# A change to a kernel

A Trainium2 kernel in raw Bass. Each change is traced through the code before it is run; then its result is given, and at the end why.

## The inputs

From the reference program:

~~~python
kernel_name = 'mk_metaformer_d4_conv_nhwc384_r4_c60a18'
~~~

The reference program's inputs, by name, type and shape:

~~~text
x: float32 [16, 16, 16, 96]
L0_conv_Wqkv: float32 [96, 288]
L0_conv_bqkv: float32 [288]
L0_conv_Wm: float32 [96, 96]
L0_conv_bm: float32 [96]
L0_conv_rel_table: float32 [49, 3]
L0_ffn_W1: float32 [384, 96]
L0_ffn_b1: float32 [384]
L0_ffn_W2: float32 [96, 384]
L0_ffn_b2: float32 [96]
L1_conv_w_qkv: float32 [96, 288]
L1_conv_w_out: float32 [96, 96]
L1_conv_b_out: float32 [96]
L1_ffn_gate_w: float32 [96, 4]
L1_ffn_gate_b: float32 [4]
L1_ffn_w1: float32 [4, 96, 384]
L1_ffn_b1: float32 [4, 384]
L1_ffn_w2: float32 [4, 384, 96]
L1_ffn_b2: float32 [4, 96]
L2_conv_w_pw1: float32 [96, 192]
L2_conv_star_scale: float32 [1]
L2_conv_star_bias: float32 [1]
L2_conv_w1: float32 [2, 8, 24, 24]
L2_conv_b1: float32 [2, 8, 24]
L2_conv_w2: float32 [2, 8, 24, 24]
L2_conv_b2: float32 [2, 8, 24]
L2_conv_w_pw2: float32 [192, 96]
L2_ffn_gate_w: float32 [96, 4]
L2_ffn_gate_b: float32 [4]
L2_ffn_w1: float32 [4, 96, 384]
L2_ffn_b1: float32 [4, 384]
L2_ffn_w2: float32 [4, 384, 96]
L2_ffn_b2: float32 [4, 96]
L3_conv_pwconv1_w: float32 [96, 192]
L3_conv_act1_scale: float32 [1]
L3_conv_act1_bias: float32 [1]
L3_conv_fc1_w: float32 [96, 24]
L3_conv_mlp_scale: float32 [1]
L3_conv_mlp_bias: float32 [1]
L3_conv_fc2_w: float32 [24, 768]
L3_conv_complex_weights: float32 [14, 8, 4, 2]
L3_conv_pwconv2_w: float32 [192, 96]
L3_ffn_gate_w: float32 [96, 4]
L3_ffn_gate_b: float32 [4]
L3_ffn_w1: float32 [4, 96, 384]
L3_ffn_b1: float32 [4, 384]
L3_ffn_w2: float32 [4, 384, 96]
L3_ffn_b2: float32 [4, 96]
~~~

## The kernel

This version passes the check below. Parts that the changes do not touch are left out, as marked.

~~~python
import numpy as np
import concourse.bass as bass
from concourse import mybir
from contextlib import ExitStack
F32 = mybir.dt.float32
F32R = mybir.dt.float32r
ALU = mybir.AluOpType
ACT = mybir.ActivationFunctionType
AX = mybir.AxisListType
P = 128
IMGS, HW, C = 16, 16, 96
TOK = IMGS * HW * HW
TILES = TOK // P
GT = 4
GROUPS = TILES // GT
GTOK = GT * P
HEADS, DH = 3, 32
QSCALE = DH ** -0.5
HID, EXP = 384, 4
# ... lines 20 to 31 left out
FG = 5
# ... lines 33 to 36 left out
def program(nc, a, out):
    ctx = ExitStack()
    with ctx:
        def sb(name, shape, dt=F32):
            return ctx.enter_context(nc.sbuf_tensor(name, shape, dt))
        def sem(name):
            return ctx.enter_context(nc.semaphore(name))
        PS = ctx.enter_context(nc.psum_tensor("PS", [P, 8, 512], F32))
        def bank(i, n=512, rows=P):
            return PS[0:rows, i, 0:n]
        TB = bank(7, 512, C)
        GP = PS[:, 4, EXP * C:EXP * C + GT * 2 * EXP]
        X = sb("X", [P, TILES * C])
        ident = sb("ident", [P, P])
# ... lines 51 to 64 left out
        onesf = sb("onesf", [P, P])
# ... lines 66 to 69 left out
        BI = sb("BI", [P, HEADS, 32])
        bm0 = sb("bm0", [P, 32])
        bm1 = sb("bm1", [P, 32])
        qT = sb("qT", [P, GTOK])
        V = sb("V", [P, GT, C])
        SC = sb("SC", [P, GT * HEADS * 64])
        mx = sb("mx", [P, HEADS * GT])
        PF = sb("PF", [P, HEADS, GT, P])
        PT = sb("PT", [P, HEADS, GTOK])
        sm = sb("sm", [P, HEADS * GT])
        rc = sb("rc", [P, HEADS * GT])
        OT = sb("OT", [C + 1, GTOK])
# ... lines 82 to 88 left out
        gsum2 = sb("gsum2", [P, 8])
        sg2 = sb("sg2", [P, CH * C])
        gmean = sb("gmean", [P, 16])
# ... lines 92 to 116 left out
        H = [sb(f"H{i}", [P, CK, GTOK]) for i in range(2)]
# ... lines 118 to 137 left out
        BL, BK, BR = 8, 24, 32
# ... lines 139 to 141 left out
        hflat = [H[i][:, :, :].rearrange("p a b -> p (a b)") for i in range(2)]
        WID = (2 * P, MED)
        R, HH = ([hflat[0][:, o:o + GT * w].rearrange("p (t m) -> p t m", t=GT) for w in WID] for o in (0, 1024))
        XP = [hflat[0][:, o:o + 1152].rearrange("p (c i r n) -> p c i r n", c=2, i=2, r=2) for o in (2048, 3200)]
        O1 = hflat[0][:, 4352:4352 + 1152].rearrange("p (q n) -> p q n", q=4)
        Z = hflat[1][:, 4608:4608 + 1152].rearrange("p (c i r n) -> p c i r n", c=2, i=2, r=2)
        CL = hflat[1][:, 0:1152].rearrange("p (c n) -> p c n", c=2)
        ZX = hflat[1][:, 1152:2304].rearrange("p (c n) -> p c n", c=2)
        XF = [hflat[0][0:C, o:o + 1024].rearrange("p (c r i f) -> p c r i f", c=2, r=2, i=2) for o in (2048, 3200)]
        HA = hflat[0][:, 4352:4352 + GT * MED].rearrange("p (t m) -> p t m", t=GT)
# ... lines 152 to 162 stand in the diff
        RB = sb("RB", [112, 3, 2 * HF])
        CW = Y2[0:NF].rearrange("p t c -> p (t c)")[:, 0:8 * HF]
        CWS = sb("CWS", [P, 8 * HF], F32R)
        fc1 = sb("fc1", [C, 24])
        fc2 = sb("fc2", [24, NF * MED])
# ... lines 168 to 182 left out
        ms_p, ms_v, ones_v, split_v = (sem(n) for n in ("ms_p", "ms_v", "ones_v", "split_v"))
        bias_pe, bias_v = sem("bias_pe"), sem("bias_v")
        wt_pe, wt_v, wm_s = sem("wt_pe"), sem("wt_v"), sem("wm_s")
        st_v, ag_p, xn_p = (sem(n) for n in ("st_v", "ag_p", "xn_p"))
        tp_pe, hi_a, lo_v, xt_used = (sem(n) for n in ("tp_pe", "hi_a", "lo_v", "xt_used"))
        xu = [sem(f"x_updated{i}") for i in range(8)]
        q_pe, k_pe, q_a, k_a, v_a, s_pe, sc_r, sc_a, mx_v, sub_v, exp_a = (
            sem(n) for n in ("q_pe", "k_pe", "q_a", "k_a", "v_a", "s_pe", "sc_r", "sc_a", "mx_v", "sub_v", "exp_a"))
        ptp_pe, pt_a, pt_v, tr_v, pv_pe, sum_v, rcp_v, nrm_v, ot_a, wo_pe = (
            sem(n) for n in ("ptp_pe", "pt_a", "pt_v", "tr_v", "pv_pe", "sum_v", "rcp_v", "nrm_v", "ot_a", "wo_pe"))
        ft_pe, fh_a, fl_v, fu_pe, y1_a, ab_v, gm1_v, gm2_v, g1_pe, g2_pe = (
            sem(n) for n in ("ft_pe", "fh_a", "fl_v", "fu_pe", "y1_a", "ab_v", "gm1_v", "gm2_v", "g1_pe", "g2_pe"))
# ... lines 195 to 232 left out
        def has(g, n, least=0, most=GROUPS - 1):
            return not isinstance(g, int) or least <= g + n <= most
        HALF = (slice(0, P // 2), slice(P // 2, P))
        def after(eng, s, value):
            if not (isinstance(value, int) and value <= 0):
# ... lines 238 to 244 stand in the diff
        def moe_walk(eng, body):
            walk(eng, body, -1, 1, 4, GROUPS - 1)
        def mixer_walk(eng, body, first):
            walk(eng, body, first, 1, 4, GROUPS)
        def opening(g):
            return isinstance(g, int) and g == -1
        def closing(g, phase):
            return isinstance(g, int) and g == GROUPS - 1 and phase < 7
# ... lines 253 to 265 left out
        def _(sp):
            with nc.allow_non_contiguous_dma(reason="small weights"):
# ... lines 268 to 296 left out
                for _ in range(1):
# ... lines 298 to 303 left out
                                     a[nx + "_b2"].rearrange("e d -> (e d)").partition_broadcast(P))\
                            .then_inc(wmoe, 16)
                        sp.dma_start(M2[x][:], a[nx + "_w2"].rearrange("e (c p) d -> p (e c) d", p=P)).then_inc(wmoe, 16)
                    sp.dma_start(tie[:], a["k_tie"]).then_inc(wfft, 16)
# ... lines 308 to 314 stand in the diff
                            sp.dma_start(PWr[l][:].rearrange("i (b k) -> i b k", b=BL)[:, :, 0:BK],
                                         a[f"{nc_}_{w}"].rearrange("i (b k) -> i b k", b=BL)).then_inc(wfft, 16)
                            for b in range(4):
                                sp.dma_start(PO[l][b * BR:b * BR + BK, :, :],
# ... lines 319 to 326 left out
                    for k in range(2):
                        for r in range(2):
                            for h in range(2):
                                rows = slice(64 * h + BR * k, 64 * h + BR * k + BK)
# ... lines 331 to 336 left out
                    for k in range(2):
                        for r in range(2):
                            for o in range(2):
                                rows, cols = (slice(64 * x + BR * k, 64 * x + BR * k + BK) for x in (r, o))
# ... lines 341 to 350 left out
                sp.wait_ge(wt_v, 7)
# ... lines 352 to 365 left out
            for g in range(GROUPS):
                sp.wait_ge(xu[7], g + 1)
                sp.dma_start(out[g * GTOK:(g + 1) * GTOK, :].rearrange("(i p) c -> p i c", p=P),
                             X[:, g * GT * C:(g + 1) * GT * C].rearrange("p (i c) -> p i c", c=C)).then_inc(stored, 16)
            sp.wait_ge(stored, 16 * GROUPS)
        @block.gpsimd
        def _(pool):
            pool.memset(half[:], -0.5).then_inc(ms_p, 1)
            pool.memset(euler[:], EULER).then_inc(ms_p, 1)
            pool.memset(quarter[:], 0.25).then_inc(ms_p, 1)
            pool.wait_ge(ms_p, 3)
            def normalise(m, eps, n, have, part, x, xn, turned, done):
                def rows(v):
# ... lines 379 to 383 left out
                pool.tensor_tensor(m2[:, 0:n], stats[:, 0:n, 2], stats[:, 0:n, 5], ALU.add).then_inc(part, 1)
# ... lines 385 to 387 left out
                pool.tensor_scalar(m2[:, 0:n], m2[:, 0:n], 1.0 / C, eps, ALU.mult, ALU.add).then_inc(part, 1)
                pool.wait_ge(part, 6 * m + 2)
                pool.tensor_tensor(ve[:, 0:n], mdif[:, 0:n], quarter[:, 0:n], ALU.mult).then_inc(part, 1)
                after(pool, turned, m)
                pool.tensor_tensor(xn, x, rows(mean), ALU.subtract).then_inc(part, 1)
                pool.wait_ge(part, 6 * m + 3)
                pool.tensor_tensor(ve[:, 0:n], ve[:, 0:n], m2[:, 0:n], ALU.add).then_inc(part, 1)
# ... lines 395 to 397 left out
                pool.tensor_tensor(xn, xn, rows(rs), ALU.mult).then_inc(done, 1)
# ... lines 399 to 406 left out
            def moe(phase, k, e):
                def body(g, p):
# ... lines 409 to 411 left out
                    if has(g, 0):
                        pool.wait_ge(gate_v, NGV * b + NGV)
                        after(pool, xu[phase], g)
                        pool.tensor_tensor(GB, G[:].unsqueeze(3).to_broadcast([P, GT, EXP, C]),
                                           B2[e][:].unsqueeze(1).to_broadcast([P, GT, EXP, C]), ALU.mult).then_inc(gb_p, 1)
                        pool.wait_ge(gb_p, n + 1)
                        pool.tensor_tensor(GB[:, :, 0:2, :], GB[:, :, 0:2, :], GB[:, :, 2:4, :], ALU.add).then_inc(gb_p, 1)
                        pool.wait_ge(gb_p, n + 2)
                        pool.tensor_tensor(GB[:, :, 0, :], GB[:, :, 0, :], GB[:, :, 1, :], ALU.add).then_inc(gb_p, 1)
# ... lines 421 to 424 left out
                    if has(g, 0):
# ... lines 426 to 428 left out
                        pool.tensor_tensor(x, x, GB[:, :, 0, :], ALU.add).then_inc(xu[phase], 1)
                moe_walk(pool, body)
            def mixer2(g, p):
                if has(g, 3, 2, PREPS[4]):
                    prep(4, 3, g + 3)
                if has(g, 0):
                    after(pool, o_v, 2 * g)
                    for c in range(2):
                        pool.wait_ge(z_a, 4 * g + 2 * c + 2)
                        pool.tensor_tensor(ZX[:, c, :], Z[:, c].rearrange("p i r n -> p (i r n)"),
                                           XP[p][:, c].rearrange("p i r n -> p (i r n)"), ALU.add).then_inc(zx_p, 1)
            def mixer3(g, p):
                def sums(order):
                    for n in order:
# ... lines 443 to 446 left out
                        for r in range(2):
                            ins = pool.tensor_tensor(o[:, :, r, :], MA[:, j, r, :].rearrange("p (e n) -> p e n", e=2),
                                                     MB[:, j, 1 - r, :].rearrange("p (e n) -> p e n", e=2), ALU.add)
# ... lines 450 to 452 left out
                if has(g, 3, 2, PREPS[6]):
                    prep(6, 5, g + 3)
                if has(g, 0):
                    sums((2, 3))
# ... lines 457 to 465 stand in the diff
            pool.memset(PWr[0][:], 0.0).then_inc(ms_p, 1)
            pool.memset(PF[:], 0.0).then_inc(ms_p, 1)
            attention(0, 0)
            for q in range(FG):
                normalise(q, EPS_T, FT, fst_v, fag_p, X[:, q * FT * C:(q + 1) * FT * C], FX, ft_pe, fxn_p)
# ... lines 471 to 480 left out
        def _(act):
            with nc.allow_non_contiguous_dma(reason="small weights"):
                act.dma_start(ident[:], a["k_ident"]).then_inc(watt, 16)
                act.dma_start(raw[0:C, 0:3 * C], a["L0_conv_Wqkv"]).then_inc(watt, 16)
                act.wait_ge(ms_v, 1)
# ... lines 486 to 495 left out
            def prep_hi(m, p, ups=None):
# ... lines 497 to 501 left out
                act.activation(XH[p][0:C, :], TB, ACT.Copy).then_inc(hi_a, 1)
# ... lines 503 to 506 left out
            def attention(phase, ka):
                bs = 32 if ka == 0 else 64
                def body(g, p):
# ... lines 510 to 512 left out
                    if has(g, 0) and ka == 1:
                        after(act, pv_pe, n)
                        for h in range(HEADS):
                            act.wait_ge(ptp_pe, 3 * g + h + 1)
                            act.activation(PT[:, h, :], bank(h), ACT.Copy).then_inc(pt_a, 1)
                    if has(g, 1):
                        act.wait_ge(sub_v, n + 2)
                        act.activation(SC[:, 0:GT * HEADS * bs], SC[:, 0:GT * HEADS * bs], ACT.Exp).then_inc(exp_a, 1)
# ... lines 521 to 539 stand in the diff
            prep_hi(0, 0)
            prep_hi(1, 1)
            attention(0, 0)
            for q in range(-1, FG):
                if 0 <= q + 1 < FG:
# ... lines 545 to 552 left out
                if 0 <= q + 1 < FG:
                    for c in range(CH):
                        act.wait_ge(cl_v, 3 * (q + 1) + c + 1)
                        after(act, fd_pe, 2 * (q + 1))
                        act.activation(YH[:, c, :], Y1[(q + 1) % 2][:, c, :], ACT.Gelu, scale=qs[:, 0:1]).then_inc(ge_a, 1)
# ... lines 558 to 560 left out
            def moe(phase, k, e):
                def gelus(b, p, lo, hi):
                    for c in GELUS[lo:hi]:
                        act.wait_ge(up_pe, CK * b + c + 1)
                        after(act, dn_pe, 4 * b - 4)
                        act.activation(H[p][:, c, :], bank(UB[c]), ACT.Gelu, bias=B1[e][:, c:c + 1]).then_inc(gelu_a, 1)
# ... lines 567 to 589 left out
            def mix_relu(kc, k, g):
# ... lines 591 to 594 left out
                for i in range(2):
                    if i == 1:
                        act.wait_ge(xt_used, 8 * k + g + 2)
                    ts = slice(2 * i, 2 * i + 2)
                    act.activation(R[kc][:, ts, :], bank(h_bank(kc, g, i), 2 * WID[kc]).rearrange("p (t m) -> p t m", t=2), ACT.Relu)\
                       .then_inc(r_a, 1)
            def mix_star(g, i):
                ts = slice(2 * i, 2 * i + 2)
                act.wait_ge(r_a, 2 * (8 + g + 1) + i + 1)
                act.activation(R[1][:, ts, :], R[1][:, ts, :], ACT.Square).then_inc(sq_a, 1)
# ... lines 605 to 608 left out
            def mix_square(g):
                for i in range(2):
                    ts = slice(2 * i, 2 * i + 2)
                    act.wait_ge(r_a, 2 * (g + 1) + i + 1)
                    act.activation(R[0][:, ts, :], R[0][:, ts, :], ACT.Square).then_inc(sq2_a, 1)
            def mix_spectrum(g, p):
                for n, j in enumerate(BY_IMAGE):
# ... lines 616 to 618 left out
                    act.activation(XP[1 - p][:, c, i, :, :], bank(dft_bank(g, j), 2 * FR).rearrange("p (r n) -> p r n", r=2), ACT.Copy,
                                   scale=SBc[0][:, 0:1]).then_inc(dc_a, 1)
# ... lines 621 to 672 left out
            def complex_weights():
                for j in range(4):
                    act.wait_ge(cw_pe, j + 1)
                    act.activation(CW[:, 2 * j * HF:2 * (j + 1) * HF], bank(CWB[j], 2 * HF, NF), ACT.Copy,
                                   scale=-1.0 if j == 3 else 1.0).then_inc(cw_a, 1)
# ... lines 678 to 703 left out
        def _(dve):
            for i in range(3):
                dve.memset(GBr[i][:, EXP:], 0.0)
            dve.memset(raw[C:P, :], 0.0).then_inc(ms_v, 1)
            def halves(hi, lo, src, count):
                dve.tensor_copy(hi, src).then_inc(split_v, 1)
                dve.wait_ge(split_v, count + 1)
                dve.tensor_tensor(lo, src, hi.bitcast(F32), ALU.subtract).then_inc(split_v, 1)
            def prep_stats(m, n, prev, this):
                if isinstance(n, int) and n >= GROUPS:
                    dve.wait_ge(this, n - GROUPS + 1)
# ... lines 715 to 723 left out
            def prep_lo(m, p, pool=None):
                dve.wait_ge(hi_a, m + 1)
                dve.tensor_tensor(XL[p][0:C, :], TB, XH[p][0:C, :].bitcast(F32), ALU.subtract).then_inc(lo_v, 1)
                if pool is not None:
                    after(dve, f1_pe, pool - 1)
                    dve.tensor_reduce(pl[:, p, :], TB.rearrange("p (i n) -> p i n", i=2), AX.X, ALU.add).then_inc(pool_v, 1)
# ... lines 730 to 736 left out
            def ffn_lo(q):
                dve.wait_ge(fh_a, q + 1)
                dve.tensor_tensor(FL[0:C, :].rearrange("p (u n) -> p u n", u=2), PS[0:C, FT_BANKS[min(q, 1)], 0:3 * P],
                                  FH[0:C, :].bitcast(F32).rearrange("p (u n) -> p u n", u=2), ALU.subtract)\
                   .then_inc(fl_v, 1)
            def first_max(q, j):
                dve.wait_ge(y1_a, 6 * q + j + 1)
                dve.tensor_reduce(am[:, 0, j:j + 1], Y1[q % 2][:, j // 2, (j % 2) * 3 * P:(j % 2 + 1) * 3 * P],
                                  AX.X, ALU.max, apply_absolute_value=True).then_inc(ab_v, 1)
            def attention(phase, ka, prev):
                bs = 32 if ka == 0 else 64
                scv = SC[:, 0:GT * HEADS * bs].rearrange("p (u j) -> p u j", j=bs)
                sct = SC[:, 0:GT * HEADS * bs].rearrange("p (t h j) -> p t h j", t=GT, h=HEADS)
                scu = SC[:, 0:GT * HEADS * bs].rearrange("p (a v j) -> p a v j", a=2, j=bs)
                S = scores(ka).rearrange("p u t h j -> p u (t h) j")
                upd = xu[phase]
                def body(g, p):
                    n, m = 8 * ka + g, 8 * ka + g
                    if has(g, 3, 2, PREPS[phase]):
                        prep_stats(m + 3, g + 3, prev, upd)
                    if has(g, 2, 2, PREPS[phase]):
# ... lines 758 to 779 stand in the diff
                    if has(g, 1):
                        dve.wait_ge(exp_a, n + 2)
                        dve.tensor_reduce(sm[:], scv, AX.X, ALU.add).then_inc(sum_v, 1)
                        dve.wait_ge(sum_v, n + 2)
                        dve.reciprocal(rc[:], sm[:]).then_inc(rcp_v, 1)
                        dve.wait_ge(rcp_v, n + 2)
                        if ka == 1:
                            after(dve, ptp_pe, 3 * g + 3)
                            for q in range(P // bs):
                                rows = slice(q * bs, (q + 1) * bs)
                                ins = dve.tensor_tensor(PF[rows, :, :, rows].rearrange("p h t j -> p t h j"), sct[rows],
                                                        rc[rows].rearrange("p (t h) -> p t h", h=HEADS).unsqueeze(3)
                                                        .to_broadcast([bs, GT, HEADS, bs]), ALU.mult)
                            ins.then_inc(nrm_v, 1)
                        else:
                            dve.tensor_tensor(scv, scv, rc[:].unsqueeze(2).to_broadcast([P, HEADS * GT, bs]), ALU.mult)\
# ... lines 796 to 806 stand in the diff
                            dve.wait_ge(xu[0], 2)
                            ffn_stats(0)
                        if g == 6:
                            ffn_lo(0)
                            ffn_stats(1)
                            expert_weights(0)
                        if g == GROUPS - 1:
                            for j in range(6):
                                first_max(0, j)
                    if ka == 1 and isinstance(g, int) and g == GROUPS:
                        mixer_weights()
                        expert_weights(1)
                attention_walk(dve, body)
            prep_stats(0, 0, (x_first, 16), None)
# ... lines 821 to 827 stand in the diff
            for i in range(2):
                ins = dve.memset(XH[i][C:C + 1, :].bitcast(F32), 1.0)
            ins.then_inc(ones_v, 1)
            prep_stats(1, 1, (x_first, 16), None)
            dve.wait_ge(watt, 16 * 12)
            for w in range(2):
                halves(WAh[w][:], WAl[w][:], raw[:, w * 3 * C:(w + 1) * 3 * C], 2 * w)
# ... lines 835 to 841 stand in the diff
            for k in range(2):
                cols = slice(16 * k, 16 * k + 16)
                ins = dve.tensor_tensor(BI[:, :, cols], bp, bm0[:, cols].unsqueeze(1).to_broadcast([P, HEADS, 16]), ALU.mult)
            ins.then_inc(bias_v, 1)
# ... lines 846 to 851 stand in the diff
            dve.wait_ge(wt_pe, 2)
            dve.tensor_copy(w2t[:], bank(2, CH * C).rearrange("p (c o) -> p c o", c=CH)).then_inc(wt_v, 1)
            dve.wait_ge(wt_v, 2)
            dve.tensor_reduce(gsum[0:C, 0:FG], w1t[:, 0:FG * gs1].rearrange("p (g n) -> p g n", g=FG), AX.X, ALU.add)
            dve.tensor_reduce(gsum2[:, 0:FG], w2t[:, :, 0:FG * gs2].rearrange("p c (g n) -> p g c n", g=FG), AX.XY, ALU.add)\
               .then_inc(wt_v, 1)
            dve.memset(W1B[:].bitcast(F32), 0.0)
# ... lines 859 to 865 stand in the diff
                c1, c2 = slice(g * gs1, (g + 1) * gs1), slice(g * gs2, (g + 1) * gs2)
                dve.tensor_scalar(sg[0:C, c1], w1t[:, c1], gmean[0:C, g:g + 1], None, ALU.is_lt)
                ins = dve.tensor_scalar(s2[:, :, c2], w2t[:, :, c2], gmean[:, 8 + g:9 + g], None, ALU.is_lt)
            ins.then_inc(wt_v, 1)
            dve.wait_ge(wt_v, 6)
            for g in range(FG):
                c1, c2 = slice(g * gs1, (g + 1) * gs1), slice(g * gs2, (g + 1) * gs2)
                dve.scalar_tensor_tensor(W1B[0:C, c1], w1t[:, c1], gmean[0:C, g:g + 1], sg[0:C, c1], ALU.is_gt, ALU.subtract)
                ins = dve.scalar_tensor_tensor(W2B[:, :, c2], w2t[:, :, c2], gmean[:, 8 + g:9 + g], s2[:, :, c2],
                                               ALU.is_gt, ALU.subtract)
            ins.then_inc(wt_v, 1)
# ... lines 877 to 882 left out
            def zero_rows(e, buffers):
                dve.wait_ge(dn_pe, 4 * GROUPS * (e + 1))
# ... lines 885 to 887 left out
            def mixer_weights():
# ... lines 889 to 892 left out
                dve.wait_ge(wfft, 16 * NWFFT)
                for i in range(2):
                    halves(PWh[i][:], PWl[i][:], PWr[i][:], MW + 3 * i)
                    w = BW1[:, :, 1, 0:64] if i == 0 else BW[1][64:P, :, 0:64]
# ... lines 897 to 906 stand in the diff
                dve.wait_ge(qs2_v, 3 * r + 1)
                dve.reciprocal(qr[:, 1:2], qe[:, 1:2])
                dve.tensor_scalar(ql[:, 1, 0:1], qe[:, 1:2], QCLIP / QB, None, ALU.mult)
                dve.tensor_scalar(ql[:, 1, 1:2], qe[:, 1:2], -QCLIP / QB, None, ALU.mult).then_inc(qs2_v, 1)
                dve.wait_ge(qs2_v, 3 * r + 2)
                dve.tensor_scalar(qs[:, 1:2], qr[:, 1:2], QB, None, ALU.mult).then_inc(qs2_v, 1)
            for q in range(-1, FG + 1):
                r, first, output = q - 1, 0 <= q + 1 < FG, 0 <= q < FG
                for j in range(6):
                    if 0 < q + 1 < FG:
                        first_max(q + 1, j)
                    if r >= 0 and j == 2:
                        dve.wait_ge(g2_pe, 2 * r + 1)
                        dve.tensor_reduce(gmx[:, 1:2], PS[0:1, 7, 256:256 + P], AX.X, ALU.max).then_inc(gm2_v, 1)
                    if r >= 0 and j == 4:
                        second_scale(r)
                if first:
                    dve.wait_ge(ab_v, 6 * (q + 2))
                    dve.tensor_reduce(am1[:, 0:1], am[:, 0, :], AX.X, ALU.max).then_inc(gm1_v, 1)
                if r >= 0:
# ... lines 927 to 929 left out
                    dve.scalar_tensor_tensor(x6(r), Y2[:], qs[:, 1:2], x6(r), ALU.mult, ALU.add).then_inc(xu[1], 1)
                if q + 3 < FG:
                    ffn_stats(q + 3)
                if first:
                    dve.wait_ge(g1_pe, 2 * (q + 1) + 1)
                    dve.tensor_reduce(gmx[:, 0:1], PS[0:1, 7, 0:P], AX.X, ALU.max).then_inc(gm1_v, 1)
                    dve.wait_ge(g1_pe, 2 * (q + 1) + 2)
                    dve.tensor_scalar(qe[:, 0:1], PS[:, 7, P:P + 1], QEPS, None, ALU.add).then_inc(qs1_v, 1)
# ... lines 938 to 940 left out
                    dve.tensor_scalar(ql[:, 0, 1:2], qe[:, 0:1], -QCLIP / QB, None, ALU.mult).then_inc(qs1_v, 1)
                    dve.wait_ge(qs1_v, 3 * (q + 1) + 2)
                    after(dve, ge_a, 3 * (q + 1))
                    dve.tensor_scalar(qs[:, 0:1], qr[:, 0:1], QB, None, ALU.mult).then_inc(qs1_v, 1)
# ... lines 945 to 949 left out
                if output:
                    after(dve, xu[1], q)
                    for u in range(2):
                        dve.wait_ge(fd_pe, 2 * q + u + 1)
                        dve.tensor_tensor(Y2[:, 3 * u:3 * u + 3, :], bank(3 + u, 3 * C).rearrange("p (t c) -> p t c", t=3),
                                          b2bc[:].unsqueeze(1).to_broadcast([P, 3, C]), ALU.add).then_inc(y2_v, 1)
                    dve.wait_ge(y2_v, 3 * q + 2)
                    dve.tensor_reduce(am1[:, 1:2], Y2[:], AX.XY, ALU.max, apply_absolute_value=True).then_inc(gm2_v, 1)
                if FG - 2 <= q < FG:
                    dve.wait_ge(fxn_p, FG)
# ... lines 960 to 963 left out
            def gating_head(b, m, b_layer):
                dve.wait_ge(xt_used, m + 1)
                dve.tensor_tensor(gs[:], GP.rearrange("p (t e) -> p t e", t=GT),
                                  GBr[b_layer][:].unsqueeze(1).to_broadcast([P, GT, 2 * EXP]), ALU.add).then_inc(gate_v, 1)
                dve.wait_ge(gate_v, NGV * b + 1)
                sc = gs[:, :, 0:EXP]
                dve.tensor_tensor(sc, sc, gs[:, :, EXP:], ALU.add).then_inc(gate_v, 1)
                dve.wait_ge(gate_v, NGV * b + 2)
                dve.tensor_reduce(smx[:], sc, AX.X, ALU.max).then_inc(gate_v, 1)
                dve.wait_ge(gate_v, NGV * b + 3)
                dve.tensor_tensor(dl[:], sc, smx[:].unsqueeze(2).to_broadcast([P, GT, EXP]), ALU.subtract).then_inc(gate_v, 1)
            def gating_tail(b):
# ... lines 976 to 980 left out
                dve.tensor_reduce(s0[:], ex[:], AX.X, ALU.add).then_inc(gate_v, 1)
# ... lines 982 to 986 left out
                dve.tensor_tensor(cg[:], cg[:], ce[:], ALU.add).then_inc(gate_v, 1)
                dve.wait_ge(gate_v, NGV * b + 7)
                dve.tensor_reduce(rk[:], cg[:], AX.X, ALU.add).then_inc(gate_v, 1)
# ... lines 990 to 1106 left out
            def routing_norm(i, n=2):
                w = n // 2
                dve.wait_ge(le_a, i + w)
                dve.tensor_reduce(lsum[:, :, 0:n], le[:, :, :, 0:n].rearrange("p f c i -> p c i f"), AX.X, ALU.add).then_inc(rt_v, w)
# ... lines 1111 to 1114 left out
                dve.tensor_tensor(RTm[:, :, 0:n, :].rearrange("p c i f -> p f c i"), le[:, :, :, 0:n],
                                  lrc[:, :, 0:n].unsqueeze(1).to_broadcast([C, NF, 2, n]), ALU.mult).then_inc(rt_m, w)
            def routing_out(i, p):
                dve.wait_ge(rt_h, i + 1)
                dve.tensor_tensor(RT[p][32:32 + NF, :, :].rearrange("p q c -> p (q c)"), bank(route_bank(i), 4 * C, NF),
                                  RT[p][0:NF, :, :].rearrange("p q c -> p (q c)").bitcast(F32), ALU.subtract).then_inc(rt_x, 1)
            def complex_weights():
# ... lines 1122 to 1126 left out
                dve.tensor_tensor(CWS[64:64 + NF, :], CW[:], CWS[0:NF, :].bitcast(F32), ALU.subtract).then_inc(cw_v, 1)
# ... lines 1128 to 1130 left out
            def mixer3(g, p):
                m = 40 + g
                prep = has(g, 2, 2, PREPS[6])
                def products(order):
                    for n in order:
# ... lines 1136 to 1141 left out
                        dve.tensor_tensor(MA[:, j, :, :], XF[p][:, c, :, i, :], W[:, 0], ALU.mult).then_inc(prod_v, 1)
                        dve.tensor_tensor(MB[:, j, :, :], XF[p][:, c, :, i, :], W[:, 1], ALU.mult).then_inc(prod_v, 1)
# ... lines 1144 to 1170 left out
        def _(pe):
            def three(o, wh, wl, xh, xl):
                pe.matmul(o, wh, xh, start=True, stop=False)
                pe.matmul(o, wh, xl, start=False, stop=False)
                return pe.matmul(o, wl, xh, start=False, stop=True)
            def prep_turn(m, windows=False, extra=None):
# ... lines 1177 to 1180 left out
                for t in range(GT):
                    o = TB[:, t * P:(t + 1) * P]
                    if windows:
                        o = o.rearrange("p (h r c) -> p r h c", h=2, r=8)
                    ins = pe.transpose(o, XN[:, t, :], ident[:])
                ins.then_inc(tp_pe, 1)
# ... lines 1187 to 1193 stand in the diff
                after(pe, fl_v, q)
                for t in range(FT):
                    ins = pe.transpose(PS[0:C, FT_BANKS[min(q, 1)].start + t // 3, (t % 3) * P:(t % 3 + 1) * P], FX[:, t, :], ident[:])
                ins.then_inc(ft_pe, 1)
            def ffn_up(q, j):
                c, u = j // 2, j % 2
                if j == 0:
                    pe.wait_ge(fl_v, q + 1)
# ... lines 1202 to 1204 left out
                pe.matmul(bank(j % 3, 3 * P), w, FL[:, us], start=False, stop=True).then_inc(fu_pe, 1)
            def attention(phase, ka):
                wh, wl = WAh[ka], WAl[ka]
                bs = 32 if ka == 0 else 64
                def body(g, p):
                    n, m = 8 * ka + g, 8 * ka + g
                    more = has(g, 1)
# ... lines 1212 to 1223 stand in the diff
                                ins = pe.matmul(scores(ka)[rows, t // 2, t % 2], qT[:, ts], kT[:, :, ts], start=True, stop=True)
                        ins.then_inc(s_pe, 1)
                    if has(g, 0):
                        pe.wait_ge(v_a, n + 1)
                        if ka == 1:
                            pe.wait_ge(nrm_v, n + 1)
                            pe.wait_ge(q_a, n + 2 if more else n + 1)
# ... lines 1231 to 1235 left out
                        else:
                            pe.wait_ge(tr_v, g + 1)
                    if has(g, -1):
                        if not has(g, 0):
                            pe.wait_ge(xu[phase], g - 1)
                        pe.wait_ge(ot_a, n)
                        for t in range(GT):
                            for rows in HALF:
                                ins = pe.matmul(PS[rows, 6, t * C:(t + 1) * C], OT[:, t * P + rows.start:t * P + rows.stop],
                                                WM[ka][:], start=True, stop=True)
                        ins.then_inc(wo_pe, 1)
# ... lines 1247 to 1279 stand in the diff
            pe.wait_ge(watt, 16 * 12)
            prep_turn(0)
            for j in range(16):
                ins = pe.matmul(PS[:, 0, j * HEADS:(j + 1) * HEADS], EH[:, j, :], rel[:], start=True, stop=True)
# ... lines 1284 to 1288 left out
            ins.then_inc(wt_pe, 1)
            for c in range(CH):
                ins = pe.transpose(PS[:, 2, c * C:(c + 1) * C], w2raw[:, c * P:(c + 1) * P], ident[0:C, 0:C])
            ins.then_inc(wt_pe, 1)
            pe.wait_ge(split_v, 4)
            pe.wait_ge(bias_v, 2)
            pe.wait_ge(wt_v, 1)
            pe.wait_ge(ms_v, 3)
            pe.wait_ge(ones_v, 1)
            attention(0, 0)
            pe.wait_ge(xu[0], GROUPS)
# ... lines 1300 to 1307 left out
            def second_max(r):
                pe.wait_ge(gm2_v, 2 * r + 1)
                pe.wait_ge(qs1_v, 3 * min(r + 1, FG - 1) + 1)
                pe.transpose(PS[0:1, 7, 256:256 + P], am1[:, 1:2], ident[:]).then_inc(g2_pe, 1)
            def second_scale(r):
                pe.wait_ge(gm2_v, 2 * r + 2)
                pe.matmul(PS[:, 7, 384:385], onesf[0:1, :], gmx[:, 1:2], start=True, stop=True).then_inc(g2_pe, 1)
            for q in range(-1, FG + 1):
# ... lines 1316 to 1325 left out
                if 0 <= q + 1 < FG:
                    pe.wait_ge(gm1_v, 2 * (q + 1) + 1)
                    after(pe, qs2_v, 3 * (q - 1) + 1)
                    pe.transpose(PS[0:1, 7, 0:P], am1[:, 0:1], ident[:]).then_inc(g1_pe, 1)
# ... lines 1330 to 1333 left out
                if 0 <= q + 1 < FG:
                    pe.wait_ge(gm1_v, 2 * (q + 1) + 2)
                    pe.matmul(PS[:, 7, P:P + 1], onesf[0:1, :], gmx[:, 0:1], start=True, stop=True).then_inc(g1_pe, 1)
# ... lines 1337 to 1339 left out
            pe.wait_ge(qs2_v, 3 * (FG - 1) + 1)
# ... lines 1341 to 1343 left out
            def moe(phase, k, e, busy):
                def up(b, p, lo, hi, turned=None):
                    for c in range(lo, hi):
                        if isinstance(b, int) and b == 8 * e:
                            if c == busy:
                                pe.wait_ge(xu[phase - 1], GROUPS)
                            if c == 5:
                                pe.wait_ge(lo_v, 8 * k + 2)
                        if c == 11 and turned is not None:
                            pe.wait_ge(lo_v, turned)
                            if phase == 5 and isinstance(b, int) and b - 8 * e + 1 >= GROUPS:
                                pe.wait_ge(pool_v, b - 8 * e + 2 - GROUPS)
# ... lines 1356 to 1360 left out
                    for c in range(lo, hi):
                        rows, cs = slice(c % 3 * 32, c % 3 * 32 + 32), slice(c * P, (c + 1) * P)
                        pe.matmul(bank(UB[c]), M1h[e][rows, cs], XL[p][rows, :], start=False, stop=True).then_inc(up_pe, 1)
                def gate(b, p):
                    after(pe, gate_v, NGV * b - NGV + 1)
                    for t in range(GT):
                        ts, o = slice(t * P, (t + 1) * P), 2 * t * EXP
# ... lines 1368 to 1430 left out
            def mix_h(kc, k, g, p):
                m = 8 * k + g
                pe.wait_ge(lo_v, m + 2)
                for t in range(GT):
                    ts = slice(t * P, (t + 1) * P)
# ... lines 1436 to 1478 left out
            def first_mlp(g, p):
                for c in range(2):
                    for r in range(2):
                        for h in range(2):
                            rows = slice(64 * h, 64 * h + 64)
# ... lines 1484 to 1552 left out
            def mixer3(g, p):
                def weights(order):
# ... lines 1555 to 1656 left out
    both = np.stack([inv2, inv2 * np.array([1, -1])[:, None, None]], 0)
# ... lines 1658 to 1671 left out
~~~

## The check

Each version is built for the chip and then run in the instruction-level simulator with its race detector on. The run must end, and the outputs must be finite and agree with the reference within bounds. A version can fail by a data race, a semaphore race, a deadlock, NaN or inf, wrong values, a read of memory that it has not written, or a refusal by the build. The simulator fills memory that was never written with NaN and refuses most reads of bytes that still belong to an earlier tile. The race detector takes semaphore waits and drains, with what follows from them, as order. Queue order serves between TensorE's matmuls and transposes, except in the row-tile case below; on another engine it does not order a compute instruction's write after an earlier compute instruction's read, whatever the distance. It also counts as data races, when nothing orders them, two engines on one PSUM bank and 32-partition quadrant, reads included; two matmuls from different row tiles of one tiling mode into one bank and quadrant; and two Pool instructions in which different Q7 cores both read or both write the same 16 partitions, the cores being counted from each operand's start partition. A wait on an engine's compute instruction covers its earlier compute instructions. Most reads of SBUF or PSUM bytes last written under another tensor's name are refused, padding included.

## Change 1, to the kernel above

~~~diff
--- before.py
+++ after.py
@@ -152,11 +152,12 @@
         OF = [hflat[1][:, o:o + 1024].rearrange("p (c i n) -> p c i n", c=2, i=2) for o in (2304, 3840)]
         PF3 = hflat[1][:, 3456:3456 + 384].rearrange("p (i n) -> p i n", i=2)
         OU = hflat[1][:, 2304:2304 + 1152].rearrange("p (c i r n) -> p c i r n", c=2, i=2, r=2)
-        PA = [hflat[1][:, o:o + HEADS * GTOK].rearrange("p (h t) -> p h t", h=HEADS) for o in (3072, 4608)]
+        PA = [hflat[1][:, o:o + GT * HEADS * 32] for o in (3072, 3456)]
         kT = hflat[0][:, 4608:4608 + HEADS * GTOK].rearrange("p (h t) -> p h t", h=HEADS)
         Y1 = [hflat[1][:, o:o + CH * FT * P].rearrange("p (c n) -> p c n", c=CH) for o in (0, CH * FT * P)]
         FX = hflat[0][:, CH * FT * P:CH * FT * P + FT * C].rearrange("p (t c) -> p t c", t=FT)
         FT_BANKS = (slice(0, 2), slice(5, 7))
+        KB, VB = (4, 1), (6, 2)
         YH = hflat[0][:, 0:CH * FT * P].rearrange("p (c n) -> p c n", c=CH)
         EH = hflat[0][0:49, 0:16 * P].rearrange("p (j n) -> p j n", j=16)
         cwx = sb("cwx", [112, 2 * NF])
@@ -238,7 +239,7 @@
                 eng.wait_ge(s, value)
         def scores(ka):
             if ka == 0:
-                return PS[:, 3:4, 0:GT * HEADS * 32].rearrange("p b (u t h j) -> p (b u) t h j", u=2, t=2, h=HEADS)
+                return PS[:, 5:6, 0:GT * HEADS * 32].rearrange("p b (u t h j) -> p (b u) t h j", u=2, t=2, h=HEADS)
             return PS[:, 3:5, 0:2 * HEADS * 64].rearrange("p u (t h j) -> p u t h j", t=2, h=HEADS)
         def attention_walk(eng, body):
             walk(eng, body, -2, 1, 4, GROUPS)
@@ -308,7 +309,7 @@
                     sp.dma_start(FDFT[:], a["k_dft"]).then_inc(wfft, 16)
                     sp.dma_start(GDFT[:], a["k_idft"]).then_inc(wfft, 16)
                     sp.dma_start(RB[:], a["k_bicubic"]).then_inc(wfft, 16)
-                    sp.wait_ge(ms_p, 5)
+                    sp.wait_ge(ms_p, 4)
                     for l, (w, nc_) in enumerate((("w_pw1", "L2_conv"), ("pwconv1_w", "L3_conv"))):
                         w2 = a["L2_conv_w_pw2" if l == 0 else "L3_conv_pwconv2_w"]
                         if l == 0:
@@ -457,9 +458,6 @@
             prep(0, 0, 0)
             prep(0, 0, 1)
             for i in range(2):
-                ins = pool.memset(PA[i], 0.0)
-            ins.then_inc(ms_p, 1)
-            for i in range(2):
                 pool.memset(BW[i][:], 0.0)
                 pool.memset(BB[i][:], 0.0)
             pool.memset(PO[0][:], 0.0)
@@ -521,19 +519,27 @@
                     if has(g, 0):
                         act.wait_ge(pv_pe, n + 1)
                         after(act, wo_pe, n)
-                        act.activation(OT[0:C, :], bank(5, 512, C), ACT.Copy).then_inc(ot_a, 1)
+                        if ka == 1:
+                            act.activation(OT[0:C, :], bank(5, 512, C), ACT.Copy).then_inc(ot_a, 1)
+                        else:
+                            act.activation(OT[0:C, :].rearrange("c (t q j) -> c q t j", t=GT, q=4),
+                                           PS[0:C, 0:4, 0:GTOK // 4].rearrange("c q (t j) -> c q t j", t=GT), ACT.Copy).then_inc(ot_a, 1)
                     if has(g, 2):
-                        act.wait_ge(q_pe, n + 3)
                         after(act, s_pe, n + 2)
-                        act.activation(qT[0:C, :], bank(0, 512, C), ACT.Copy, scale=QSCALE).then_inc(q_a, 1)
+                        if ka == 1:
+                            act.wait_ge(q_pe, n + 3)
+                            act.activation(qT[0:C, :], bank(0, 512, C), ACT.Copy, scale=QSCALE).then_inc(q_a, 1)
                         act.wait_ge(k_pe, n + 3)
                         for h in range(HEADS):
                             rows = slice(h * DH, (h + 1) * DH)
-                            ins = act.activation(kT[rows, h, :], PS[rows, 1, :], ACT.Copy)
+                            ins = act.activation(kT[rows, h, :], PS[rows, KB[ka], :], ACT.Copy)
                         ins.then_inc(k_a, 1)
+                        if ka == 0:
+                            act.wait_ge(q_pe, n + 3)
+                            act.activation(qT[0:C, :], bank(0, 512, C), ACT.Copy, scale=QSCALE).then_inc(q_a, 1)
                     if has(g, 1):
                         act.wait_ge(xt_used, m + 2)
-                        act.activation(V[:].rearrange("p t c -> p (t c)"), bank(2, GT * C), ACT.Copy).then_inc(v_a, 1)
+                        act.activation(V[:].rearrange("p t c -> p (t c)"), bank(VB[ka], GT * C), ACT.Copy).then_inc(v_a, 1)
                     if has(g, 3, 2, PREPS[phase]):
                         prep_hi(m + 3, 1 - p)
                 attention_walk(act, body)
@@ -758,22 +764,14 @@
                         prep_lo(m + 2, p)
                     if has(g, 1):
                         dve.wait_ge(s_pe, n + 2)
+                        dve.tensor_reduce(mx[:].rearrange("p (u v) -> p u v", u=2), S, AX.X, ALU.max).then_inc(mx_v, 1)
+                        dve.wait_ge(mx_v, n + 2)
                         if ka == 0:
                             after(dve, tr_v, g + 1)
-                            dve.tensor_tensor(sct, scores(0).rearrange("p u t h j -> p (u t) h j"),
-                                              BI[:].unsqueeze(1).to_broadcast([P, GT, HEADS, bs]), ALU.add).then_inc(sc_r, 1)
-                            dve.wait_ge(sc_r, n + 2)
-                            dve.tensor_reduce(mx[:], scv, AX.X, ALU.max).then_inc(mx_v, 1)
-                        else:
-                            dve.tensor_reduce(mx[:].rearrange("p (u v) -> p u v", u=2), S, AX.X, ALU.max).then_inc(mx_v, 1)
-                        dve.wait_ge(mx_v, n + 2)
-                        if ka == 0:
-                            dve.tensor_tensor(scv, scv, mx[:].unsqueeze(2).to_broadcast([P, HEADS * GT, bs]), ALU.subtract)\
-                               .then_inc(sub_v, 1)
                         else:
                             after(dve, nrm_v, n + 1)
-                            dve.tensor_tensor(scu, S, mx[:].rearrange("p (u v) -> p u v", u=2).unsqueeze(3)
-                                              .to_broadcast([P, 2, GT * HEADS // 2, bs]), ALU.subtract).then_inc(sub_v, 1)
+                        dve.tensor_tensor(scu, S, mx[:].rearrange("p (u v) -> p u v", u=2).unsqueeze(3)
+                                          .to_broadcast([P, 2, GT * HEADS // 2, bs]), ALU.subtract).then_inc(sub_v, 1)
                     if has(g, -1):
                         dve.wait_ge(wo_pe, n)
                         dve.tensor_tensor(xg(g - 1), xg(g - 1), bank(6, GT * C), ALU.add).then_inc(upd, 1)
@@ -796,11 +794,7 @@
                                .then_inc(nrm_v, 1)
                             dve.wait_ge(nrm_v, n + 2)
                             after(dve, pv_pe, g)
-                            for q in range(P // bs):
-                                rows = slice(q * bs, (q + 1) * bs)
-                                ins = dve.transpose(PA[1 - p][rows, :, :].rearrange("p h (t j) -> p t h j", t=GT)[:, :, :, rows],
-                                                    sct[rows])
-                            ins.then_inc(tr_v, 1)
+                            dve.transpose(PA[1 - p], SC[:, 0:GT * HEADS * bs]).then_inc(tr_v, 1)
                     if ka == 0 and isinstance(g, int):
                         if g == 5:
                             dve.wait_ge(xn_p, 8)
@@ -821,7 +815,6 @@
             for i in range(2):
                 dve.memset(XH[i][C:P, :].bitcast(F32), 0.0)
                 dve.memset(XL[i][C:P, :].bitcast(F32), 0.0)
-            dve.memset(qT[C:P, :], 0.0)
             dve.memset(OT[C:C + 1, :], 1.0)
             dve.memset(onesf[:], 1.0).then_inc(ms_v, 1)
             dve.wait_ge(ms_v, 2)
@@ -835,7 +828,7 @@
             prep_lo(0, 0)
             dve.memset(FH[C:P].bitcast(F32), 0.0)
             dve.memset(FL[C:P].bitcast(F32), 0.0)
-            dve.memset(kT, 0.0).then_inc(ms_v, 1)
+            dve.memset(kT[0:C], 0.0).then_inc(ms_v, 1)
             prep_lo(1, 1)
             dve.wait_ge(bias_pe, 1)
             bp = bank(0, 16 * HEADS).rearrange("p (j h) -> p h j", h=HEADS)
@@ -846,6 +839,9 @@
             dve.wait_ge(bias_v, 1)
             dve.tensor_tensor(BI[:], BI[:], bm1[:].unsqueeze(1).to_broadcast([P, HEADS, 32]), ALU.add).then_inc(bias_v, 1)
             dve.wait_ge(bias_v, 2)
+            dve.tensor_copy(qT[C:P, :].rearrange("p (r j) -> p r j", j=32), ident[C:P, C:P].unsqueeze(1).to_broadcast([P - C, GTOK // 32, 32]))
+            dve.tensor_copy(kT[C:P].rearrange("p h (r j) -> p h r j", j=32),
+                            BI[C:P].unsqueeze(2).to_broadcast([P - C, HEADS, GTOK // 32, 32])).then_inc(bias_v, 1)
             gs1, gs2 = HID // FG, C // FG
             dve.wait_ge(wt_pe, 1)
             dve.tensor_copy(w1t[:], bank(1, HID, C)).then_inc(wt_v, 1)
@@ -859,7 +855,7 @@
             dve.memset(W2B[:], 0.0).then_inc(wt_v, 1)
             dve.wait_ge(wt_pe, 3)
             dve.tensor_scalar(gmean[:, 0:FG], bank(3, FG), 1.0 / (gs1 * C), None, ALU.mult)
-            dve.tensor_scalar(gmean[:, 8:8 + FG], bank(4, FG), 1.0 / (gs2 * HID), None, ALU.mult).then_inc(wt_v, 1)
+            dve.tensor_scalar(gmean[:, 8:8 + FG], PS[:, 3, 16:16 + FG], 1.0 / (gs2 * HID), None, ALU.mult).then_inc(wt_v, 1)
             dve.wait_ge(wt_v, 5)
             s2 = sg2[:].rearrange("p (c o) -> p c o", c=CH)
             for g in range(FG):
@@ -897,10 +893,11 @@
                     if i == 0:
                         dve.tensor_scalar(SBc[0][:, 2:3], SBc[0][:, 1:2], float(HW), None, ALU.mult)
                     dve.tensor_scalar(w, w, -1.0, None, ALU.mult).then_inc(split_v, 1)
-            dve.wait_ge(ms_p, 4)
             attention(0, 0, (xin, 16 * 3))
             dve.wait_ge(xu[0], GROUPS)
-            dve.wait_ge(ms_p, 6)
+            dve.wait_ge(s_pe, GROUPS)
+            dve.memset(qT[C:P, :], 0.0).then_inc(ms_v, 1)
+            dve.wait_ge(ms_p, 5)
             def second_scale(r):
                 dve.wait_ge(g2_pe, 2 * r + 2)
                 dve.tensor_scalar(qe[:, 1:2], PS[:, 7, 384:385], QEPS, None, ALU.add).then_inc(qs2_v, 1)
@@ -1187,7 +1184,7 @@
             def weight_sums():
                 pe.wait_ge(wt_v, 3)
                 pe.matmul(PS[:, 3, 0:FG], onesf[0:C, :], gsum[0:C, 0:FG], start=True, stop=True)
-                pe.matmul(PS[:, 4, 0:FG], onesf[:], gsum2[:, 0:FG], start=True, stop=True).then_inc(wt_pe, 1)
+                pe.matmul(PS[:, 3, 16:16 + FG], onesf[:], gsum2[:, 0:FG], start=True, stop=True).then_inc(wt_pe, 1)
                 pe.wait_ge(wt_v, 5)
             def ffn_turn(q):
                 pe.wait_ge(fxn_p, q + 1)
@@ -1212,12 +1209,18 @@
                     if ka == 0 and isinstance(g, int) and g == GROUPS - 1:
                         pe.wait_ge(q_a, GROUPS)
                         pe.wait_ge(k_a, GROUPS)
+                        pe.wait_ge(ot_a, GROUPS - 1)
                         ffn_turn(0)
                     if more:
                         pe.wait_ge(q_a, n + 2)
                         pe.wait_ge(k_a, n + 2)
                         if has(g, 0):
                             pe.wait_ge(sub_v, n + 1)
+                        if isinstance(g, int) and g == -1:
+                            if ka == 0:
+                                pe.wait_ge(bias_v, 3)
+                            else:
+                                pe.wait_ge(ms_v, 4)
                         for t in range(GT):
                             for w in range(P // bs):
                                 rows, ts = slice(w * bs, (w + 1) * bs), slice(t * P + w * bs, t * P + (w + 1) * bs)
@@ -1247,33 +1250,49 @@
                     if has(g, 0):
                         if ka == 1:
                             pe.wait_ge(pt_a, 3 * g + 3)
-                        weights = PT if ka == 1 else PA[p]
-                        after(pe, ot_a, n)
+                        elif isinstance(g, int) and g == GROUPS - 1:
+                            pe.wait_ge(fl_v, 1)
+                        if not has(g, -1):
+                            after(pe, ot_a, n)
                         for t in range(GT):
-                            for h in range(HEADS):
-                                rows = slice(h * DH, (h + 1) * DH)
-                                o = PS[rows, 5, t * P:(t + 1) * P]
-                                if ka == 1:
-                                    o = o.rearrange("p (r h c) -> p h r c", h=2, r=8)
-                                ins = pe.matmul(o, V[:, t, rows], weights[:, h, t * P:(t + 1) * P], start=True, stop=True)
+                            if ka == 1:
+                                for h in range(HEADS):
+                                    rows = slice(h * DH, (h + 1) * DH)
+                                    o = PS[rows, 5, t * P:(t + 1) * P].rearrange("p (r h c) -> p h r c", h=2, r=8)
+                                    ins = pe.matmul(o, V[:, t, rows], PT[:, h, t * P:(t + 1) * P], start=True, stop=True)
+                            else:
+                                for q in range(P // bs):
+                                    keys = slice(q * bs, (q + 1) * bs)
+                                    for h in range(HEADS):
+                                        rows = slice(h * DH, (h + 1) * DH)
+                                        ins = pe.matmul(PS[rows, q, t * bs:(t + 1) * bs], V[keys, t, rows],
+                                                        PA[p][keys, (t * HEADS + h) * bs:(t * HEADS + h + 1) * bs], start=True, stop=True)
                         ins.then_inc(pv_pe, 1)
                     if has(g, 2):
                         xh, xl = XH[p], XL[p]
                         pe.wait_ge(lo_v, m + 3)
-                        three(bank(0, 512, C), wh[:, 0:C], wl[:, 0:C], xh[:], xl[:]).then_inc(q_pe, 1)
-                        three(bank(1, 512, C), wh[:, C:2 * C], wl[:, C:2 * C], xh[:], xl[:]).then_inc(k_pe, 1)
+                        if ka == 1:
+                            three(bank(0, 512, C), wh[:, 0:C], wl[:, 0:C], xh[:], xl[:]).then_inc(q_pe, 1)
+                        three(bank(KB[ka], 512, C), wh[:, C:2 * C], wl[:, C:2 * C], xh[:], xl[:]).then_inc(k_pe, 1)
+                        if ka == 0:
+                            if has(g, 0):
+                                pe.wait_ge(ot_a, n + 1)
+                            three(bank(0, 512, C), wh[:, 0:C], wl[:, 0:C], xh[:], xl[:]).then_inc(q_pe, 1)
                     if ka == 0 and isinstance(g, int) and g == -2:
                         weight_sums()
                     if more:
                         xh, xl = XH[1 - p], XL[1 - p]
+                        if ka == 0 and has(g, -1):
+                            pe.wait_ge(xu[0], g)
                         for t in range(GT):
                             ts = slice(t * P, (t + 1) * P)
-                            ins = three(PS[:, 2, t * C:(t + 1) * C], xh[:, ts], xl[:, ts], wh[:, 2 * C:], wl[:, 2 * C:])
+                            ins = three(PS[:, VB[ka], t * C:(t + 1) * C], xh[:, ts], xl[:, ts], wh[:, 2 * C:], wl[:, 2 * C:])
                         ins.then_inc(xt_used, 1)
                     if has(g, 3, 2, PREPS[phase]):
                         prep_turn(m + 3, ka == 1 and has(g, 3))
                     if ka == 0 and isinstance(g, int) and g == GROUPS - 1:
                         pe.wait_ge(wt_v, 7)
+                        pe.wait_ge(ot_a, GROUPS)
                         for j in range(6):
                             ffn_up(0, j)
                 attention_walk(pe, body)
~~~

### Trace

1. Hunks in order.
 - `PA` shrinks to two 384-wide strips of `hflat[1]` at 3072 and 3456. `KB=(4,1)` and `VB=(6,2)` are new.
 - `scores(0)` moves from bank 3 to bank 5.
 - SP waits `ms_p` 4 instead of 5.
 - Pool loses the `PA` memset and its increment.
 - ACT for ka=0 copies OT from banks 0-3, K from bank 4 (before Q) and V from bank 6.
 - DVE drops the BI add and reduces S directly. One transpose replaces four.
 - The `qT[C:P]` memset goes and `kT` is zeroed only on 0:C. Copies of ident and BI fill rows 96-127, raising `bias_v` to 3.
 - The second weight sum moves to bank 3, columns 16:21.
 - DVE drops its `ms_p` 4 wait and changes 6 to 5. It zeroes `qT[C:P]` after the first attention (`ms_v` 4).
 - PE gets 32x32 PV matmuls, K before Q, and waits on `ot_a`, `xu[0]`, `fl_v`, `bias_v`, `ms_v`.

2. Is the bias arithmetic preserved? `scores` multiplies `qT[:, ts]` by `kT[:, :, ts]` over 128 rows. Rows 96-127 of qT are a 32x32 identity repeated 16 times. Rows 96-127 of kT hold `BI[96+r,h,j]` per window. The product adds `BI[96+i,h,j]` to query i, unscaled because QSCALE applies only to rows 0:C. This needs BI to repeat every 32 partitions and its mask to be finite, as 0 times infinity is NaN. The printed `BI [P, HEADS, 32]`, with two 16-column halves, fits a period of 32.

3. Who writes those rows first? DVE has waited `watt` 192 (ident) and `bias_v` 2 (BI). Both copies precede `bias_v` 3, and PE waits for 3 at g=-1 before the first scores. `kT[0:C]` is zeroed before `bias_v` 2, which PE awaits before attention, so ACT's kT write after `k_pe` follows the memset. Shapes are [32,16,32] and [32,3,16,32], which match.

4. Does ka=1 see stale bias? DVE waits `s_pe` 8, zeroes `qT[C:P]` and raises `ms_v`. The printed increments are raw 1, onesf 2, kT 3, qT 4. PE waits 4 at g=-1 of ka=1. With qT zero there, finite kT rows add nothing.

5. `ms_p`: three constants give 3, PWr 4, PF 5. SP needs PWr (4) and DVE needs PF (5), so the renumbering agrees. The dropped DVE wait guarded the PA zero fill. PA is now written whole: [128,384] from `SC[:, 0:384]`.

6. Transpose layout. The Trainium skill's vector page describes a grid of independently transposed 32x32 blocks. So `PA[32q+j,(t,h,i)] = SC[32q+i,(t,h,j)]`. PV takes `V[keys,t,rows]` with K=32 and M=32, and that PA block, giving dh by query at `PS[rows,q,32t+i]`. OT's `c (t q j) -> c q t j` puts it at t*128+q*32+j, which is right. Keys starting at 96 are legal, since the Trainium skill's TensorE page lists starts 0/32/64/96.

7. Do row tiles collide? Row tile q writes only bank q, for all t and h, so two row tiles never share a bank. The Q, FFN and weight matmuls into these banks use the full-height mode.

8. Banks 0-3. In body g=0, PE waited `q_a` 2, so Q(1) has left bank 0. Banks 1-3 held w1t, w2t and weight sums, and `weight_sums` ends with `wt_v` 5, after both gmean reads. PV(0) raises `pv_pe` 1 and ACT copies OT, raising `ot_a` 1. PE waits `ot_a` n+1=1 before Q(2) enters bank 0. At g=3 the `has(g,-1)` branch waits `ot_a` 3 before PV(3), so OT(2) has been read. At g=7 PE waits `q_a` 8, `k_a` 8 and `ot_a` 7, then `ffn_turn(0)` fills banks 0-1. `fl_v` 1 follows `fh_a` 1, so both readers finish before PV(7). `ot_a` 8 precedes `ffn_up` on banks 0-2.

9. Bank 6, shared by V and WO. Body g=3: `v_a` 4 means V(3) was copied. WO(2) is then written, DVE adds it and `xu[0]` reaches 3. PE waits `xu[0]` 3 before V(4), and `xt_used` lets ACT read. ACT and DVE reads of the bank are therefore ordered. At g=0 there is no WO, and `v_a` 1 frees V(0). At g=7 no V follows. At g=8 PE waits `xu[0]` 7 before WO(7). No overlap remains.

10. Banks 4 and 5. K(g+2) is written after `k_a` n+2. Scores(g+1) follow `sub_v` n+1, so both DVE reads of scores(g) are over. DVE's gmean no longer reads bank 4, where K(1) could meet it. The two weight sums share bank 3 in disjoint columns, each a complete `start=True` product.

11. Did the removed `sc_r` wait protect `mx`? The new reduce overwrites mx, which sub(g) reads, and DVE queue order does not cover a write after a read. The reduce waits `s_pe` n+2, which PE raises only after `sub_v` n+1. That chain orders it. SC is overwritten by sub(g+1) after `tr_v` g+1, the transpose that read it. PA[1-p] is rewritten after `pv_pe` g, the PV that read it.

12. Does ACT's reordering overwrite early? `after(act, s_pe, n+2)` still precedes both the kT and qT writes. V(g+1) is copied after `pv_pe` n+1 in the same body.

13. Is there a cycle? PE body g waits `ot_a` n+1. ACT needs `sub_v` n+2 (from `s_pe` n+2, already issued), `pv_pe` n+1 and `wo_pe` n, all issued earlier. PE's `xu[0]` g needs `wo_pe` g, also issued. At g=7, `fl_v` 1 needs DVE past its body-6 transpose (`pv_pe` 6) and ACT's FFN high part. ACT's placement of that part and of the Y1 copies is left out. If they come at the start of body 7 and after attention respectively, no cycle forms.

14. Storage overlap: `Y1[1]` spans 2304-4608 and covers both PA strips. PE waits `xu[0]` 8 after attention, before FFN chunk 1, so every PA read is finished. Y1[0] ends at 2304.

15. Forecast: the riskiest new access is V in bank 6 beside WO, closed by `pe.wait_ge(xu[0], g)` and by `v_a` n+1. The mx overwrite is closed through `sub_v` and `s_pe`. Residual doubt lies in the unprinted mask values and ACT's FFN placement. No printed line produces a failure, so a pass is expected.

Verdict before the run: it passes the check (chance of passing: 86 in 100).

### Result

The version passed the check. It also gave the right result on a Trainium2 chip.

## Why change 1 passed

A near version failed with a data race:

~~~text
PsumBankConflict: PSUM bank conflict (core 0): DVE READ(PS) and the earlier PE WRITE(PS) both use PSUM bank 3, partitions 0-31, and nothing orders them: the earlier instruction is PE instruction #105 and engine DVE is only synchronized with PE instructions through #92.
Prior Instruction I-8047 :  PE Matmult out=[dt.float32@PS_set+1952:[[4096, 32], [1, 32]]] in=[dt.float32@H1_set+3168:[[6144, 32], [1, 32]], dt.float32@V_set+96:[[384, 32], [1, 32]]] start_tensor_calc=True stop_tensor_calc=True tile_size=(32, 32) tile_position=(0, 0) 
[cut]
~~~

From that version to this one (the hunks that bear on the fault; 3 others are left out):

~~~diff
--- before.py
+++ after.py
@@ -158,5 +158,5 @@
         FX = hflat[0][:, CH * FT * P:CH * FT * P + FT * C].rearrange("p (t c) -> p t c", t=FT)
         FT_BANKS = (slice(0, 2), slice(5, 7))
-        PV0 = slice(3, 7)
+        KB, VB = (4, 1), (6, 2)
         YH = hflat[0][:, 0:CH * FT * P].rearrange("p (c n) -> p c n", c=CH)
         EH = hflat[0][0:49, 0:16 * P].rearrange("p (j n) -> p j n", j=16)
@@ -240,5 +240,5 @@
         def scores(ka):
             if ka == 0:
-                return PS[:, 3:4, 0:GT * HEADS * 32].rearrange("p b (u t h j) -> p (b u) t h j", u=2, t=2, h=HEADS)
+                return PS[:, 5:6, 0:GT * HEADS * 32].rearrange("p b (u t h j) -> p (b u) t h j", u=2, t=2, h=HEADS)
             return PS[:, 3:5, 0:2 * HEADS * 64].rearrange("p u (t h j) -> p u t h j", t=2, h=HEADS)
         def attention_walk(eng, body):
@@ -524,17 +524,21 @@
                         else:
                             act.activation(OT[0:C, :].rearrange("c (t q j) -> c q t j", t=GT, q=4),
-                                           PS[0:C, PV0, 384:512].rearrange("c q (t j) -> c q t j", t=GT), ACT.Copy).then_inc(ot_a, 1)
+                                           PS[0:C, 0:4, 0:GTOK // 4].rearrange("c q (t j) -> c q t j", t=GT), ACT.Copy).then_inc(ot_a, 1)
                     if has(g, 2):
-                        act.wait_ge(q_pe, n + 3)
                         after(act, s_pe, n + 2)
-                        act.activation(qT[0:C, :], bank(0, 512, C), ACT.Copy, scale=QSCALE).then_inc(q_a, 1)
+                        if ka == 1:
+                            act.wait_ge(q_pe, n + 3)
+                            act.activation(qT[0:C, :], bank(0, 512, C), ACT.Copy, scale=QSCALE).then_inc(q_a, 1)
                         act.wait_ge(k_pe, n + 3)
                         for h in range(HEADS):
                             rows = slice(h * DH, (h + 1) * DH)
-                            ins = act.activation(kT[rows, h, :], PS[rows, 1, :], ACT.Copy)
+                            ins = act.activation(kT[rows, h, :], PS[rows, KB[ka], :], ACT.Copy)
                         ins.then_inc(k_a, 1)
+                        if ka == 0:
+                            act.wait_ge(q_pe, n + 3)
+                            act.activation(qT[0:C, :], bank(0, 512, C), ACT.Copy, scale=QSCALE).then_inc(q_a, 1)
                     if has(g, 1):
                         act.wait_ge(xt_used, m + 2)
-                        act.activation(V[:].rearrange("p t c -> p (t c)"), bank(2, GT * C), ACT.Copy).then_inc(v_a, 1)
+                        act.activation(V[:].rearrange("p t c -> p (t c)"), bank(VB[ka], GT * C), ACT.Copy).then_inc(v_a, 1)
                     if has(g, 3, 2, PREPS[phase]):
                         prep_hi(m + 3, 1 - p)
@@ -1206,4 +1210,5 @@
                         pe.wait_ge(q_a, GROUPS)
                         pe.wait_ge(k_a, GROUPS)
+                        pe.wait_ge(ot_a, GROUPS - 1)
                         ffn_turn(0)
                     if more:
@@ -1246,5 +1251,8 @@
                         if ka == 1:
                             pe.wait_ge(pt_a, 3 * g + 3)
-                        after(pe, ot_a, n)
+                        elif isinstance(g, int) and g == GROUPS - 1:
+                            pe.wait_ge(fl_v, 1)
+                        if not has(g, -1):
+                            after(pe, ot_a, n)
                         for t in range(GT):
                             if ka == 1:
@@ -1258,5 +1266,5 @@
                                     for h in range(HEADS):
                                         rows = slice(h * DH, (h + 1) * DH)
-                                        ins = pe.matmul(PS[rows, PV0.start + q, 384 + t * bs:384 + (t + 1) * bs], V[keys, t, rows],
+                                        ins = pe.matmul(PS[rows, q, t * bs:(t + 1) * bs], V[keys, t, rows],
                                                         PA[p][keys, (t * HEADS + h) * bs:(t * HEADS + h + 1) * bs], start=True, stop=True)
                         ins.then_inc(pv_pe, 1)
@@ -1264,13 +1272,20 @@
                         xh, xl = XH[p], XL[p]
                         pe.wait_ge(lo_v, m + 3)
-                        three(bank(0, 512, C), wh[:, 0:C], wl[:, 0:C], xh[:], xl[:]).then_inc(q_pe, 1)
-                        three(bank(1, 512, C), wh[:, C:2 * C], wl[:, C:2 * C], xh[:], xl[:]).then_inc(k_pe, 1)
+                        if ka == 1:
+                            three(bank(0, 512, C), wh[:, 0:C], wl[:, 0:C], xh[:], xl[:]).then_inc(q_pe, 1)
+                        three(bank(KB[ka], 512, C), wh[:, C:2 * C], wl[:, C:2 * C], xh[:], xl[:]).then_inc(k_pe, 1)
+                        if ka == 0:
+                            if has(g, 0):
+                                pe.wait_ge(ot_a, n + 1)
+                            three(bank(0, 512, C), wh[:, 0:C], wl[:, 0:C], xh[:], xl[:]).then_inc(q_pe, 1)
                     if ka == 0 and isinstance(g, int) and g == -2:
                         weight_sums()
                     if more:
                         xh, xl = XH[1 - p], XL[1 - p]
+                        if ka == 0 and has(g, -1):
+                            pe.wait_ge(xu[0], g)
                         for t in range(GT):
                             ts = slice(t * P, (t + 1) * P)
-                            ins = three(PS[:, 2, t * C:(t + 1) * C], xh[:, ts], xl[:, ts], wh[:, 2 * C:], wl[:, 2 * C:])
+                            ins = three(PS[:, VB[ka], t * C:(t + 1) * C], xh[:, ts], xl[:, ts], wh[:, 2 * C:], wl[:, 2 * C:])
                         ins.then_inc(xt_used, 1)
                     if has(g, 3, 2, PREPS[phase]):
~~~

The easiest place to break is the PSUM bank sharing around the 32x32 PV matmuls. In ka=0 they write `PS[rows, q, t * bs:(t + 1) * bs]`, banks 0 to 3, while DVE reads scores from `PS[:, 5:6, ...]`. The banks are disjoint, so DVE's reduce and subtract need no order against PV. In the near version PV wrote `PS[rows, PV0.start + q, 384 + t * bs:...]`, banks 3 to 6, and scores sat in bank 3. The message names a DVE read and an earlier PE 32x32 matmul at `tile_position=(0, 0)` on bank 3, partitions 0-31, with `V_set` and `H1_set` operands: a PV matmul. The DVE instruction is not named; likely it is the reduce or subtract of the next group's scores, which PE issued before PV; of PE's increments for that body, these reads wait only for `s_pe`. Disjoint columns do not help: the check, from its text and the message, and the Trainium skill's PSUM page count bank and quadrant.

Moving PV to banks 0-3 creates new sharing with Q. `pe.wait_ge(q_a, n + 2)` closes it before PV, and `pe.wait_ge(ot_a, n + 1)` before the next Q. Scores in bank 5, K in 4 and V in 6 stay off PV's banks; `pe.wait_ge(xu[0], g)` orders V against WO.

The trace in hindsight. The forecast was right. Steps 7 to 10 decided it: they separate PV, Q, K, scores, V and WO by bank or by wait. Step 10 did not state outright that scores in bank 5 must be clear of PV's banks 0 to 3, the very point the near version broke, though its bank assignments imply it. One clause of step 10 is false: K(1) could not have met DVE's gmean read in bank 4, because PE leaves `weight_sums` only after `wt_v` 5, as step 8 says, and K(1) comes later. With the sum left in bank 4, the conflict would have been with K(0): PE writes it in body -2 just before `weight_sums`, and ACT's copy of it is unordered against the second sum's matmul and DVE's gmean read. The move to bank 3 removes that, so the verdict stands. Step 2 rested on left-out lines for the mask values and the period of `BI`; the pass settles that the values agree. Step 13 rested on a guess about where ACT does the FFN high part and the Y1 copies; the pass settles that no deadlock follows in the simulator, and the chip run ended with the right result too.

To carry over. Here no wait stands between DVE's reads of the scores and PV, so the scores had to be in a bank PV does not write.
